# A change to a kernel

A Trainium2 kernel in raw Bass. Each change is traced through the code before it is run; then its result is given, and at the end why.

## The inputs

From the reference program:

~~~python
kernel_name = 'mk_conv_preact_d2_conv_nchw192_r2_4ca40f'
~~~

The reference program's inputs, by name, type and shape:

~~~text
x: float32 [4, 96, 128, 128]
L0_conv_ln_w: float32 [96]
L0_conv_ln_b: float32 [96]
L0_conv_q_w: float32 [96, 96]
L0_conv_q_dw: float32 [96, 1, 3, 3]
L0_conv_kv_w: float32 [48, 96]
L0_conv_kv_dw: float32 [48, 1, 3, 3]
L0_conv_proj_w: float32 [96, 96]
L0_conv_temperature: float32 [8, 1, 1]
L1_conv_w1: float32 [96, 96, 1, 1]
L1_conv_w3: float32 [96, 96, 3, 3]
L1_conv_w5: float32 [96, 96, 5, 5]
L1_conv_wd: float32 [96, 96, 3, 3]
L1_conv_wf: float32 [96, 384, 1, 1]
~~~

## The kernel

This version passes the check below. Parts that the changes do not touch are left out, as marked.

~~~python
from contextlib import ExitStack
import concourse.bass as bass
from concourse import mybir
def build_program(nc, x, ln_w, ln_b, q_w, q_dw, kv_w, kv_dw, proj_w, temperature, w1, w3, w5, wd, wf, out):
    f32, f16, i32 = mybir.dt.float32, mybir.dt.float16, mybir.dt.int32
    ALU = mybir.AluOpType
    ACT = mybir.ActivationFunctionType
    AX = mybir.AxisListType
    B, C, H, W = x.shape
    P = 128
    HEADS, GROUPS = 8, 32
    CG = C // GROUPS
    KV = kv_w.shape[0]
    KC = KV // 2
    HD = C // HEADS
    CO = C + KV
    QK = C + KC
    EPS = 1e-5
    BANK = 512
    AR = BANK // W
    AT = H // AR
    AD = 4
    NP = CO + C
    DC = 6
    DK = CO // DC
    DM = 3 * DC
    BW = 129
    GR = 8
    GS = H // GR
    VP = 32
    SR = 8
    SS = H // SR
    SI = SR + 4
    WP = W + 4
    TAPS = 25
    XP = 2
    XL = SR * W // BANK
    YSCALE = 64.0
    WTOP = 4096.0
    KIND_TAPS = (2, 3, 3)
    KIND_AT = (0, 2, 5)
    TERMS = (((1, None), (3, None)), ((0, None), (2, 1), (4, 3)), ((0, 1), (2, 3), (4, None)))
    FOLD = [t for kind in TERMS for t in kind]
    HR = SR // 2
    HC = W // 2
    ROWS = [HR + t - 1 for t in KIND_TAPS]
    COLS = [HC + t - 1 for t in KIND_TAPS]
    OUTS = HR * HC
    MEM = [(0, 0), (1, 0), (2, 0), (0, 1), (0, 2), (1, 1), (2, 1), (1, 2), (2, 2)]
    TIME = [(0, 0), (0, 1), (0, 2), (1, 0), (2, 0), (1, 1), (1, 2), (2, 1), (2, 2)]
    PSBANK = dict(zip(TIME, (0, 1, 2, 3, 4, 5, 6, 7, 2)))
    AT_EL, PART_END = {}, 0
# ... lines 53 to 55 left out
    WIDE = AT_EL[(0, 1)]
    PLAIN = AT_EL[(1, 1)]
    HALF = (PART_END + 1) // 2
    TWO_ROWS = [(0, True), (2, True), (4, False), (5, True), (7, False)]
    LOWS = {}
# ... lines 61 to 66 left out
                            for rt in range(KIND_AT[rk], KIND_AT[rk] + KIND_TAPS[rk])]
    NLOW = len(TWO_ROWS) + 16
    ctx = ExitStack()
    with ctx:
        def sb(name, shape, dt=f32):
            return ctx.enter_context(nc.sbuf_tensor(name, shape, dt))
        START = 4
        counted = []
        def sem(name):
            counted.append(ctx.enter_context(nc.semaphore(name)))
            return counted[-1]
        def plain_sem(name):
            return ctx.enter_context(nc.semaphore(name))
        X = sb("X", [C, (H + 2 * XP) * W])
        Q = sb("Q", [P, CO, H])
        work = sb("work", [P, 6592])
        W16 = sb("W16", [P, (2 * 64 + NLOW) * C], f16)
        taps16 = lambda k: W16[:, k * 64 * C:(k + 1) * 64 * C].rearrange("p (r x c) -> p r x c", r=8, x=8)
        wh = taps16(0)
        wl = taps16(1)
        wp = W16[:, 2 * 64 * C:].rearrange("p (n c) -> p n c", c=C)
        W32 = W16[0:C].bitcast(f32)
        FOLDED_AT = (2 * 64 + NLOW) * C // 2 - 5 * 5 * C
        folded = W32[:, FOLDED_AT:].rearrange("p (y n) -> p y n", y=5)
        proj = sb("proj", [C, NP])
        V = sb("V", [P, 3, 3 * CO])
        band = sb("band", [P, BW])
        ident = sb("ident", [P, P])
        center = sb("center", [C, C])
        gmean = sb("gmean", [C, C])
        pT = sb("pT", [C, C])
        cbias = sb("cbias", [P, CO])
        stats = sb("stats", [C, AT, 6])
        small = sb("small", [P, 64])
        edge = sb("edge", [C, 4, SS])
        emask = sb("emask", [C, 2, SS])
        vr = sb("vr", [P, AD, AR])
        sd = sb("sd", [P, AD, AR])
        rr = sb("rr", [P, AD, AR])
        epsc = sb("epsc", [P, 1])
        amask = sb("amask", [C, KC])
        tsums = sb("tsums", [C, 4, AT // 2])
        ps = ctx.enter_context(nc.psum_tensor("ps", [P, 8, BANK], f32))
        sq = work[:, 0:2 * AR * C].rearrange("p (i r c) -> p i r c", i=2, r=AR)
        pq = work[:, 768:768 + 2 * AR * CO].rearrange("p (i r c) -> p i r c", i=2, r=AR)
        y1 = work[0:C, 4000:4000 + AD * BANK].rearrange("p (i n) -> p i n", i=AD)
        att = work[:, 0:4 * P]
        mblk = work[:, 4 * P:4 * P + 4 * C].rearrange("p (j c) -> p j c", j=4)
        junk = [work[0:C, a:a + BANK] for a in (900, 900 + BANK)]
        T = work[:, 1940:1940 + 2 * DM * BW].rearrange("p (i m x) -> p i m x", i=2, m=DM)
        vT = work[:, 1940:1940 + AT * P]
        S = work[:, 0:2 * GR * QK].rearrange("p (i r c) -> p i r c", i=2, r=GR)
        vs = work[:, 6040:6040 + 2 * GR * VP].rearrange("p (i r c) -> p i r c", i=2, r=GR)
        Qf = Q[:, :, :].rearrange("p c h -> p (c h)")
        halfs = lambda k: Qf[:, k * HALF:(k + 1) * HALF].bitcast(f16)
        hi = [halfs(i) for i in range(2)]
        hi2 = [halfs(2 + i) for i in range(2)]
        lo = [halfs(4 + i) for i in range(2)]
        low = halfs(6)[0:C]
        y2 = Qf[0:C, 7 * HALF:7 * HALF + SI * WP].rearrange("p (r w) -> p r w", w=WP)
        rsum = Qf[0:C, 7 * HALF + SI * WP:7 * HALF + (SI + ROWS[0]) * WP].rearrange("p (r w) -> p r w", w=WP)
        assert 7 * HALF + (SI + ROWS[0]) * WP <= CO * H
        csum = work[0:C, 0:SI * COLS[0]].rearrange("p (r w) -> p r w", w=COLS[0])
        rcsum = work[0:C, SI * COLS[0]:(SI + ROWS[0]) * COLS[0]].rearrange("p (r w) -> p r w", w=COLS[0])
        ob = work[0:C, 1920:1920 + SR * W]
        mid = [work[0:C, 4000 + i * OUTS:4000 + (i + 1) * OUTS] for i in range(3)]
        part_view = lambda t, part: t[:, AT_EL[part]:AT_EL[part] + ROWS[part[0]] * COLS[part[1]]] \
            .rearrange("p (r w) -> p r w", w=COLS[part[1]])
        def both(t, ck):
            a = AT_EL[1, ck]
            return t[:, a:a + 2 * ROWS[1] * COLS[ck]].rearrange("p (s r w) -> p s r w", s=2, w=COLS[ck])
        def plain_views(t):
            grid = y2.rearrange("p (k s) (j c) -> p c s k j", s=2, c=2)
            return [(both(t[0:C], 1 + c), grid[:, c]) for c in range(2)]
        def sum_views(t):
            grid = rsum.rearrange("p k (j c) -> p c k j", c=2)
            return [(part_view(t[0:C], (0, 1 + c)), grid[:, c]) for c in range(2)] + \
                   [(both(t[0:C], 0), csum.rearrange("p (k s) j -> p s k j", s=2)), (part_view(t[0:C], (0, 0)), rcsum)]
        raw5 = Qf[0:C, 0:2400]
        raw3 = Qf[0:C, 2400:2400 + 864]
        rawd = Qf[0:C, 3264:3264 + 864]
        raw1 = Qf[0:C, 4128:4128 + 96]
        rawf = Qf[0:C, 4224:4224 + 384]
        wfT = Qf[0:C, 4608:4608 + 384].rearrange("p (b c) -> p b c", b=4)
        rawdw = Qf[:, 7392:7392 + 9 * CO].rearrange("p (m d) -> p m d", d=3)
        turned = Qf[:, 5000:5000 + 3 * CO]
        rdiff = work[0:C, 0:4 * 5 * C].rearrange("p (k x c) -> p k x c", k=4, x=5)
        fastrow = [W32[:, a:a + 8 * C].rearrange("p (x c) -> p x c", x=8) for a in (3 * 4 * C, 64 * C)]
        qw = Qf[0:C, 8700:8700 + 96]
        kvw = Qf[0:KV, 8796:8796 + 96]
        pw = Qf[0:C, 8892:8892 + 96]
        wT = Qf[0:C, 9000:9000 + CO]
        wTs = Qf[0:C, 9150:9150 + CO]
        lnbb = Qf[0:C, 9300:9300 + P]
        res = Qf[:, 9500:9500 + 3 * 43].rearrange("p (k i) -> p k i", k=3)
        onesr = Qf[0:1, 9700:9700 + P]
        def col(i, n=C):
            return small[0:n, i:i + 1]
        LNW, LNB, TEMP, MEAN, VAR, MG, DEV, VG, RSTD, SA, SBI, AMAX, POW, WSC, OSC, DIAG, RN, NMX, DEN, RDEN, RES0 = range(21)
        GMAX, FMAX = 25, 26
        def pair(name):
            return [sem(name + "0"), sem(name + "1")]
        s_w = plain_sem("weights_loaded")
        UG = 4
        s_first = [plain_sem("first_rows_loaded%d" % k) for k in range(SS // UG)]
        s_x = pair("rows_loaded")
        s_pool0 = plain_sem("constants_made")
        s_pt = plain_sem("setup_products")
        s_dv = plain_sem("setup_vector_steps")
        s_fold = plain_sem("setup_scalar_steps")
        s_fmax = plain_sem("largest_folded_weights")
        s_V = plain_sem("depthwise_taps_turned")
        s_split = plain_sem("weight_split_steps")
        s_st = sem("image_vector_steps")
        s_pst = sem("image_products")
        s_exp = sem("softmax_exponentials")
        s_y1 = sem("normed_tile")
        s_pa = sem("projected_tile")
        s_sq = sem("squared_tile")
        s_vr = sem("variance_sum")
        s_sd = sem("deviation_of_tile")
        s_rr = sem("rstd_of_tile")
        s_sqrt = sem("square_roots")
        s_pq = sem("scaled_tile")
        s_q = sem("stored_tile")
        s_T = sem("band_matrices")
        s_dw = sem("depthwise_chunk")
        s_qd = sem("stored_chunk")
        s_S = pair("gram_strip")
        s_vs = pair("value_strip")
        s_g = pair("gram_products")
        s_vt = pair("value_transposed")
        s_vc = pair("value_copied")
        s_o = sem("attention_tile")
        s_x1 = sem("x1_tile")
        s_bn = sem("tile_statistics")
        s_xs = sem("x1_tile_sums")
        s_y2 = sem("normed_rows")
        s_rs = sem("row_sums")
        s_sum = sem("all_sums")
        s_h = sem("high_parts")
        s_l = sem("low_parts")
        s_ext = pair("parts_placed")
        s_extlo = pair("low_parts_placed")
        EXT, EXTLO = 4 * 16, 5 * 16
        NPLACES = 24
        s_cv = sem("convolved_part")
        s_m0 = sem("shared_part_copied")
        s_mid = sem("partial_outputs")
        s_res = sem("residual_added")
        s_out = sem("output_written")
        SV = 10
        s_wt = plain_sem("weights_placed")
        NLOADS = 13
        N_RES, N_AMAX, N_GMAX, N_WSC = 7, 8, 10, 14
        N_COPIES = 4
        N_TURNED = 3 * (3 + 2)
        N_SPLIT = 4 + 8 * (8 + 2) + 1
        NPOOL = 22
        N_MEAN, N_VG, N_AFF = 1, 4, 7
        N_DIAG, N_SCALED, N_NMX, N_ATT, N_MBLK = (N_AFF + k for k in (4, 6, 9, 11, 15))
        N_TILES = N_MBLK + 5
        NST, NPST = N_TILES + N_AFF + 4, 6
        block = ctx.enter_context(nc.Block())
        class Steps:
            def __init__(self, s, base=0):
                self.s, self.base, self.n = s, base, 0
            def done(self, ins):
                ins.then_inc(self.s, 1)
                self.n += 1
            def value(self):
                return self.base + self.n
        @block.sync
        def _(sync):
            loads = [
                (qw, q_w), (kvw, kv_w), (pw, proj_w),
                (raw1, w1.rearrange("m c a b -> m (c a b)")),
                (raw3, w3.rearrange("m c a b -> m (c a b)")),
                (raw5, w5.rearrange("m c a b -> m (c a b)")),
                (rawd, wd.rearrange("m c a b -> m (c a b)")),
                (rawf, wf.rearrange("m c a b -> m (c a b)")),
                (col(LNW), ln_w.rearrange("(c o) -> c o", o=1)),
                (col(LNB), ln_b.rearrange("(c o) -> c o", o=1)),
                (col(TEMP), bass.AP(tensor=temperature.tensor, offset=0, ap=[[1, HEADS], [0, HD], [1, 1]])),
                (rawdw[:, 0:3 * C, :].rearrange("p m d -> p (m d)"),
                 bass.AP(tensor=q_dw.tensor, offset=0, ap=[[0, P], [1, 9 * C]])),
                (rawdw[:, 3 * C:3 * CO, :].rearrange("p m d -> p (m d)"),
                 bass.AP(tensor=kv_dw.tensor, offset=0, ap=[[0, P], [1, 9 * KV]])),
            ]
            for s_ in counted:
# ... lines 257 to 260 left out
            def load_rows(image, m, loaded):
                sync.dma_start(X[:, bass.ds(m * SR * W + XP * W, SR * W)] if not isinstance(m, int) else
                               X[:, (m * SR + XP) * W:((m + 1) * SR + XP) * W],
                               x[image, :, m * SR:(m + 1) * SR, :].rearrange("o c h w -> (o c) (h w)")).then_inc(loaded, 16)
# ... lines 265 to 268 left out
            for k, (rt, second) in enumerate(TWO_ROWS):
                for row in range(1 + second):
                    for ct in range(2):
                        q = 2 * row + ct
                        places.append((wp[32 * q:32 * q + 32, k, :], wh[64:C, rt + row, ct, :]))
            for ck in (1, 2):
                for q in range(3):
# ... lines 276 to 280 left out
            def place_low(b, m, i):
                for steps, start, end in ((2, PLAIN, PART_END), (6, 0, PLAIN)):
                    sync.wait_ge(s_h, (b * SS + m) * 6 + steps + START)
                    sync.dma_start(hi2[i][0:C, start:end], hi[i][0:C, start:end]).then_inc(s_ext[i], 16)
                sync.wait_ge(s_l, (b * SS + m) * 6 + 6 + START)
                copies = [(hi[i][C:P], 0, 0, 0, PART_END), (hi2[i][C:P], 32, 0, 0, PART_END),
                          (lo[i][0:32], 64, 0, 0, PART_END), (lo[i][32:64], 64, 1, 0, PART_END - 1),
                          (lo[i][64:96], 64, COLS[0], 0, WIDE), (lo[i][96:P], 64, COLS[0] + 1, 0, WIDE),
                          (lo[i][64:96], 64, 2, WIDE, PART_END - 2)]
                for k, (dst, channel, shift, start, end) in enumerate(copies):
                    sync.dma_start(dst[:, start:end], low[channel:channel + 32, start + shift:end + shift]) \
                        .then_inc(s_ext[i] if k < 2 else s_extlo[i], 16)
            with sync.Fori(0, B) as b:
                place_low(b, 0, 0)
                place_low(b, 1, 1)
                for m in range(SS):
                    i = m % 2
                    with sync.If(b < B - 1):
                        sync.wait_ge(s_res, b * SS + m + 1 + START)
                        sync.wait_ge(s_y2, (b * SS + min(m + 1, SS - 1) + 1) * 3 + START)
                        load_rows(bass.ds((b + 1) % B, 1), m, s_x[i])
                    sync.wait_ge(s_mid, (b * SS + m + 1) * SV + START)
                    sync.dma_start(out[bass.ds(b, 1), :, m * SR:(m + 1) * SR, :].rearrange("o c h w -> (o c) (h w)"),
                                   ob).then_inc(s_out, 16)
                    if m < SS - 2:
# ... lines 306 to 308 left out
        def _(pool):
            n = [0]
            def link(ins):
                n[0] += 1
                ins.then_inc(s_pool0, 1)
                pool.wait_ge(s_pool0, n[0])
# ... lines 315 to 336 left out
            link(pool.affine_select(out=m3[:, 0, :], in_=m3[:, 0, :], compare_op=ALU.is_ge, fill=-1e30, base=C // 2 - 1,
                                    pattern=[[0, KC // 2]], channel_multiplier=-1))
            link(pool.affine_select(out=m3[:, 1, :], in_=m3[:, 1, :], compare_op=ALU.is_ge, fill=-1e30, base=-(C // 2),
                                    pattern=[[0, KC // 2]], channel_multiplier=1))
            link(pool.memset(emask[:], 1.0))
            link(pool.memset(emask[:, 0, 0:1], 0.0))
# ... lines 343 to 362 left out
            def split_weights():
                split = Steps(s_split)
                def step(ins):
                    split.done(ins)
                    pool.wait_ge(s_split, split.value())
# ... lines 368 to 388 left out
                assert split.n == N_SPLIT
            with pool.Fori(0, B) as b:
                with pool.Fori(0, AT // 2) as t2:
                    for i in range(2):
                        pool.wait_ge(s_pq, b * AT + t2 * 2 + i + 1 + START)
                        pool.tensor_tensor(Q[:, :, bass.ds((t2 * 2 + i) * AR, AR)].rearrange("p c r -> p r c"), pq[:, i],
                                           cbias[:].unsqueeze(1).broadcast_to([P, AR, CO]), ALU.add).then_inc(s_q, 1)
                with pool.If(b < 1):
                    pool.wait_ge(s_q, AT + START)
                    split_weights()
                with pool.Fori(0, SS) as m:
                    pool.wait_ge(s_mid, (b * SS + m) * SV + 6 + START)
                    pool.tensor_tensor(ob, ob, X[:, bass.ds(m * SR * W + XP * W, SR * W)], ALU.add).then_inc(s_res, 1)
        @block.tensor
        def _(pe):
            setup = Steps(s_pt)
            mm, tr = nc.tensor.matmul, nc.tensor.transpose
            idc = ident[0:C, 0:C]
            pe.wait_ge(s_w, NLOADS * 16)
# ... lines 408 to 413 left out
            pe.wait_ge(s_dv, 4)
            setup.done(mm(ps[0:C, 2, 0:CO], center[:], wTs, start=True, stop=True))
            setup.done(mm(ps[:, 3, 0:CO], lnbb, wT, start=True, stop=True))
            k3, k5, kd = (a.rearrange("m (c t) -> m c t", c=C) for a in (raw3, raw5, rawd))
            for t in range(TAPS):
# ... lines 419 to 428 left out
                for m, (w, br) in enumerate(terms):
                    last = mm(ps[0:C, (4 + t // 5) % 8, t % 5 * C:(t % 5 + 1) * C], w, wfT[:, br, :],
                              start=m == 0, stop=m == len(terms) - 1)
                if t % 5 == 4:
                    setup.done(last)
            pe.wait_ge(s_dv, N_AMAX)
            setup.done(tr(ps[0:1, 1, 0:C], col(AMAX), idc))
            pe.wait_ge(s_dv, N_GMAX)
            pe.wait_ge(s_fold, N_COPIES)
            setup.done(mm(ps[0:C, 2, 0:1], onesr[0:1, 0:C], small[0:1, GMAX:GMAX + 1], start=True, stop=True))
            pe.wait_ge(s_fold, N_COPIES + 5)
            def keep_warm(bank, count):
                for _ in range(count):
                    mm(ps[:, bank, 0:P], ident[:], ident[:], start=True, stop=True)
            def group_means(st, first):
                pe.wait_ge(s_st, first + N_MEAN + START)
                st.done(mm(ps[0:C, 7, 0:1], gmean[:], col(MEAN), start=True, stop=True))
                keep_warm(0, 4)
                pe.wait_ge(s_st, first + N_VG + START)
                st.done(mm(ps[0:C, 7, 0:1], gmean[:], col(VG), start=True, stop=True))
            with pe.Fori(0, B) as b:
                st = Steps(s_pst, b * NPST)
                pe.wait_ge(s_m0, b * SS + START)
                keep_warm(0, 12)
                group_means(st, b * NST)
                keep_warm(0, 9)
                with pe.Fori(0, AT // AD) as t4:
                    for i in range(AD):
                        n = b * AT + t4 * AD + i
                        pe.wait_ge(s_y1, n + 1 + START)
                        pe.wait_ge(s_pq, n + 1 - AD + START)
                        for r in range(AR):
                            last = mm(ps[:, 2 * i + r // 2, r % 2 * 256:r % 2 * 256 + NP], y1[:, i, r * W:(r + 1) * W],
                                      proj[:], start=True, stop=True)
                        last.then_inc(s_pa, 1)
                pe.wait_ge(s_pq, b * AT + AT - AD + 1 + START)
                keep_warm(0, 27)
                with pe.Fori(0, DK // 2) as k2:
                    for i in range(2):
                        n = b * DK + k2 * 2 + i
                        pe.wait_ge(s_q, (b + 1) * AT + START)
                        pe.wait_ge(s_T, n + 1 + START)
                        pe.wait_ge(s_qd, n - 1 + START)
                        for c in range(DC):
                            o = ps[:, 4 + 2 * i + c // 3, c % 3 * H:(c % 3 + 1) * H]
                            src = Q[:, bass.ds((k2 * 2 + i) * DC + c, 1), :].rearrange("p o h -> p (o h)")
                            mm(o, T[:, i, 3 * c + 1, 0:W], src, start=True, stop=False)
                            mm(o[:, 1:H], T[:, i, 3 * c, 0:W], src[:, 0:H - 1], start=False, stop=False)
                            last = mm(o[:, 0:H - 1], T[:, i, 3 * c + 2, 0:W], src[:, 1:H], start=False, stop=True)
                        last.then_inc(s_dw, 1)
                def gram(g2, first):
                    for i in range(2):
                        n = b * (GS // 2) + g2
                        pe.wait_ge(s_S[i], n + 1 + START)
                        for r in range(GR):
                            last = mm(ps[0:QK, 0, 0:QK], S[:, i, r, :], S[:, i, r, :],
                                      start=first and i == 0 and r == 0, stop=True, skip_group_check=True)
                        last.then_inc(s_g[i], 1)
                        pe.wait_ge(s_vs[i], n + 1 + START)
                        pe.wait_ge(s_vc[i], n + START)
                        for j in range(GR // 4):
                            last = tr(ps[:, 1 + i, j * P:(j + 1) * P],
                                      vs[:, i, 4 * j:4 * j + 4, :].rearrange("p r c -> p (r c)"), ident[:])
                        last.then_inc(s_vt[i], 1)
                gram(0, True)
                with pe.Fori(1, GS // 2) as g2:
                    gram(g2, False)
                keep_warm(4, 7)
                pe.wait_ge(s_st, b * NST + N_SCALED + START)
                st.done(tr(ps[0:QK, 3, 0:QK], att[0:QK, P:P + QK], ident[0:QK, 0:QK]))
                keep_warm(4, 5)
                pe.wait_ge(s_st, b * NST + N_ATT + START)
                st.done(mm(ps[:, 3, 0:C], att[0:C, 3 * P:4 * P], pT[:], start=True, stop=True))
                keep_warm(4, 4)
                with pe.Fori(0, AT // AD) as t4:
                    for i in range(AD):
                        for j in range(2):
                            pe.wait_ge(s_vc[j], (b + 1) * (GS // 2) + START)
                        pe.wait_ge(s_st, b * NST + N_MBLK + START)
                        pe.wait_ge(s_x1, b * AT + t4 * AD + i + 1 - AD + START)
                        for j in range(AR):
                            last = mm(ps[0:C, 4 + i, j * W:(j + 1) * W], mblk[:, j, :],
                                      vT[:, bass.ds((t4 * AD + i) * P, P)], start=True, stop=True)
                        last.then_inc(s_o, 1)
                keep_warm(0, 22)
                group_means(st, b * NST + N_TILES)
                keep_warm(0, 64)
                assert st.n == NPST
                with pe.Fori(0, SS // 2) as m2:
                    for i in range(2):
                        m = b * SS + m2 * 2 + i
                        for q, part in enumerate(TIME):
                            rk, ck = part
                            h, h2, l = (part_view(t[i], part) for t in (hi, hi2, lo))
                            window = lambda t, r_, c_: t[:, r_:r_ + HR, c_:c_ + HC]
                            steps = []
                            for r_ in range(KIND_TAPS[rk]):
                                for c_ in range(KIND_TAPS[ck]):
                                    rt, ct = KIND_AT[rk] + r_, KIND_AT[ck] + c_
                                    steps.append((wh[:, rt, ct, :], window(h, r_, c_)))
                                    steps.append((wl[:, rt, ct, :], window(h2, r_, c_)))
                            for rt, ct, rows, k in LOWS[part]:
                                steps.append((wp[0:rows, k, :], window(l[0:rows], rt - KIND_AT[rk], ct - KIND_AT[ck])))
                            if q == 0:
                                pe.wait_ge(s_wt, NPLACES * 16)
                                pe.wait_ge(s_h, m * 6 + 6 + START)
                                pe.wait_ge(s_ext[i], (b * (SS // 2) + m2 + 1) * EXT + START)
                                pe.wait_ge(s_m0, m + START)
                            elif q == 1:
                                pe.wait_ge(s_mid, m * SV + START)
                            elif q == 8:
                                pe.wait_ge(s_mid, m * SV + 2 + START)
                            for k, (w, src) in enumerate(steps):
                                if q == 0 and k == len(steps) - len(LOWS[part]):
                                    pe.wait_ge(s_extlo[i], (b * (SS // 2) + m2 + 1) * EXTLO + START)
                                last = mm(ps[0:C, PSBANK[part], 0:OUTS], w, src, start=k == 0, stop=k == len(steps) - 1)
                            last.then_inc(s_cv, 1)
        @block.scalar
        def _(act):
# ... lines 548 to 558 left out
            def deviation(products):
                act.wait_ge(s_pst, products + START)
                act.activation(col(RSTD), ps[0:C, 7, 0:1], ACT.Sqrt, bias=epsc[0:C]).then_inc(s_sqrt, 1)
            with act.Fori(0, B) as b:
                deviation(b * NPST + 2)
                act.wait_ge(s_st, b * NST + N_AFF + START)
                def normed(t, i):
                    act.wait_ge(s_pa, b * AT + t + 1 - AD + START)
                    act.activation(y1[:, i, :], X[:, bass.ds(t * BANK + XP * W, BANK)], ACT.Identity,
                                   bias=col(SBI), scale=col(SA)).then_inc(s_y1, 1)
                def squares(t, i):
                    act.wait_ge(s_pa, b * AT + t + 1 + START)
                    act.wait_ge(s_vr, b * AT + t - 1 + START)
                    act.activation(sq[:, i % 2], ps[:, 2 * i:2 * i + 2, :].rearrange("p b (r c) -> p (b r) c", r=2)[:, :, CO:NP],
                                   ACT.Square, scale=float(C) ** -0.5).then_inc(s_sq, 1)
                def deviations(t, i):
                    act.wait_ge(s_vr, b * AT + t + 1 + START)
                    act.activation(sd[:, i, :], vr[:, i, :], ACT.Sqrt, bias=epsc[:]).then_inc(s_sd, 1)
                with act.Fori(0, 1) as t4:
                    for i in range(AD):
                        normed(t4 * AD + i, i)
                with act.Fori(0, AT // AD - 1) as t4:
                    for i in range(AD):
                        squares(t4 * AD + i, i)
                        normed(t4 * AD + AD + i, i)
                        deviations(t4 * AD + i, i)
                for i in range(AD):
                    squares(AT - AD + i, i)
                    deviations(AT - AD + i, i)
                with act.Fori(0, DK // 2) as k2:
                    for i in range(2):
                        act.wait_ge(s_dw, b * DK + k2 * 2 + i + 1 + START)
                        act.activation(Q[:, bass.ds((k2 * 2 + i) * DC, DC), :].rearrange("p (k c) h -> p k (c h)", k=2),
                                       ps[:, 4 + 2 * i:6 + 2 * i, 0:3 * H], ACT.Copy).then_inc(s_qd, 1)
                act.wait_ge(s_qd, (b + 1) * DK + START)
                with act.Fori(0, GS // 2) as g2:
                    n = b * (GS // 2) + g2
                    for i in range(2):
                        act.wait_ge(s_vt[i], n + START)
                        act.activation(vs[:, i, :, 0:KC], Q[:, QK:CO, bass.ds((g2 * 2 + i) * GR, GR)].rearrange("p c r -> p r c"),
                                       ACT.Copy).then_inc(s_vs[i], 1)
                    for i in range(2):
                        act.wait_ge(s_vt[i], n + 1 + START)
                        act.activation(vT[:, bass.ds((g2 * 2 + i) * 2 * P, 2 * P)], ps[:, 1 + i, 0:2 * P], ACT.Copy).then_inc(s_vc[i], 1)
                act.wait_ge(s_st, b * NST + N_DIAG + START)
                act.activation(col(DIAG, QK), col(DIAG, QK), ACT.Sqrt).then_inc(s_sqrt, 1)
                act.wait_ge(s_st, b * NST + N_NMX + START)
                act.activation(att[0:C, 2 * P + 32:2 * P + 32 + KC], att[0:C, 2 * P:2 * P + KC], ACT.Exp, bias=col(NMX),
                               accum_out=col(DEN)).then_inc(s_exp, 1)
                with act.Fori(0, AT // 2) as t2:
                    act.wait_ge(s_x1, b * AT + t2 * 2 + 1 + START)
                    xt = X[:, bass.ds(t2 * 2 * BANK + XP * W, BANK)]
                    act.wait_ge(s_xs, (b * (AT // 2) + t2) * 2 - 1 + START)
                    act.activation(junk[0], xt, ACT.Copy, scale=1.0 / BANK,
                                   accum_out=tsums[:, 0, bass.ds(t2, 1)]).then_inc(s_xs, 1)
                    act.wait_ge(s_xs, (b * (AT // 2) + t2) * 2 + START)
                    act.activation(junk[1], xt, ACT.Square, bias=col(MEAN), scale=-1.0,
                                   accum_out=tsums[:, 1, bass.ds(t2, 1)]).then_inc(s_xs, 1)
                deviation(b * NPST + 6)
                def prepare(m, i, gate):
# ... lines 619 to 622 left out
                    for lo_, hi_, bias, scale in ((2, SI - 2, col(SBI), col(SA)),
                                                  (0, 2, edge[:, 1, bass.ds(m, 1)], edge[:, 0, bass.ds(m, 1)]),
                                                  (SI - 2, SI, edge[:, 3, bass.ds(m, 1)], edge[:, 2, bass.ds(m, 1)])):
                        if lo_ == 0:
                            act.wait_ge(s_st, (b + 1) * NST + START)
                        act.activation(y2[:, lo_:hi_, 2:2 + W],
                                       X[:, bass.ds(m * SR * W + lo_ * W, (hi_ - lo_) * W)].rearrange("p (r w) -> p r w", w=W),
                                       ACT.Identity, bias=bias, scale=scale).then_inc(s_y2, 1)
                    act.wait_ge(s_y2, n * 3 + 3 + START)
# ... lines 632 to 638 left out
                def shared(m, q, dst):
                    act.wait_ge(s_cv, (b * SS + m) * 9 + q + 1 + START)
                    act.wait_ge(s_mid, (b * SS + m) * SV + START)
                    act.activation(dst, ps[0:C, PSBANK[TIME[q]], 0:OUTS], ACT.Copy, scale=col(OSC)).then_inc(s_m0, 1)
                prepare(0, 0, False)
                prepare(1, 1, False)
                with act.Fori(0, SS // 2 - 1) as m2:
                    for i in range(2):
                        shared(m2 * 2 + i, 0, mid[0])
                        prepare(m2 * 2 + 2 + i, i, True)
                for i in range(2):
                    shared(SS - 2 + i, 0, mid[0])
        @block.vector
        def _(dve):
            v = nc.vector
            setup = Steps(s_dv)
            def link(steps, ins):
                steps.done(ins)
                dve.wait_ge(steps.s, steps.value())
# ... lines 658 to 667 left out
            def statistics(m):
                for k in range(XL):
                    v.bn_stats(stats[:, bass.ds(m * XL + k, 1), :].rearrange("p o s -> p (o s)"),
                               X[:, bass.ds((m * XL + k) * BANK + XP * W, BANK)]).then_inc(s_bn, 1)
            def first_statistics(k):
                dve.wait_ge(s_first[k], UG * 16)
                with dve.Fori(k * UG, (k + 1) * UG) as m:
                    statistics(m)
            for k in range(SS // UG - 1):
                first_statistics(k)
            dve.wait_ge(s_pt, 14)
            for k in range(5):
                v.tensor_reduce(small[0:C, FMAX + k:FMAX + k + 1], ps[0:C, (4 + k) % 8, 0:5 * C], AX.X, ALU.max,
                                apply_absolute_value=True).then_inc(s_fmax, 1)
            dve.wait_ge(s_fmax, 5)
            link(setup, v.tensor_reduce(col(AMAX), small[0:C, FMAX:FMAX + 5], AX.X, ALU.max))
# ... lines 684 to 692 left out
            link(setup, v.tensor_scalar(col(WSC), col(WSC), WTOP, None, ALU.mult))
            assert setup.n == N_WSC
            link(setup, v.tensor_scalar(col(OSC), col(POW), 1.0 / (WTOP * YSCALE), None, ALU.mult))
            first_statistics(SS // UG - 1)
            def affine(st, pst, root, tiles, scale):
                dve.wait_ge(s_bn, tiles + START)
                v.memset(col(MG), 0.0)
                link(st, v.bn_aggr(small[0:C, MEAN:MEAN + 2], stats[:].rearrange("p t s -> p (t s)")))
                dve.wait_ge(s_pst, pst + 1 + START)
                link(st, v.tensor_copy(col(MG), ps[0:C, 7, 0:1]))
                link(st, v.tensor_tensor(col(DEV), col(MEAN), col(MG), ALU.subtract))
                link(st, v.scalar_tensor_tensor(col(VG), col(DEV), col(DEV), col(VAR), ALU.mult, ALU.add))
                dve.wait_ge(s_sqrt, root + START)
                link(st, v.reciprocal(col(RSTD), col(RSTD)))
                link(st, v.tensor_scalar(col(SA), col(RSTD), scale, None, ALU.mult))
                st.done(v.scalar_tensor_tensor(col(SBI), col(MG), -1.0, col(SA), ALU.mult, ALU.mult))
            with dve.Fori(0, B) as b:
                st = Steps(s_st, b * NST + START)
                affine(st, b * NPST, b * 3 + 1, b * 3 * AT // 2 + AT, 1.0)
                def variances(t, i):
                    dve.wait_ge(s_sq, b * AT + t + 1 + START)
                    v.tensor_reduce(vr[:, i, :], sq[:, i % 2], AX.X, ALU.add).then_inc(s_vr, 1)
                def scaled(t, i):
                    n = b * AT + t
                    dve.wait_ge(s_sd, n + 1 + START)
                    v.reciprocal(rr[:, i, :], sd[:, i, :]).then_inc(s_rr, 1)
                    dve.wait_ge(s_rr, n + 1 + START)
                    dve.wait_ge(s_q, n - 1 + START)
                    v.tensor_tensor(pq[:, i % 2], ps[:, 2 * i:2 * i + 2, :].rearrange("p b (r c) -> p (b r) c", r=2)[:, :, 0:CO],
                                    rr[:, i, :].unsqueeze(2).broadcast_to([P, AR, CO]), ALU.mult).then_inc(s_pq, 1)
                variances(0, 0)
                with dve.Fori(0, AT // AD - 1) as t4:
                    for i in range(AD):
                        variances(t4 * AD + i + 1, (i + 1) % AD)
                        scaled(t4 * AD + i, i)
                for i in range(AD):
                    if i < AD - 1:
                        variances(AT - AD + i + 1, i + 1)
                    scaled(AT - AD + i, i)
                with dve.Fori(0, DK // 2) as k2:
                    for i in range(2):
                        dve.wait_ge(s_dw, b * DK + k2 * 2 + i - 1 + START)
                        dve.wait_ge(s_out, b * SS * 16 + START)
                        dve.wait_ge(s_V, N_TURNED)
                        taps = V[:, :, bass.ds((k2 * 2 + i) * DM, DM)].rearrange("p j m -> p m j").unsqueeze(2)
                        mask = band[:].rearrange("p (i j) -> p i j", j=3).unsqueeze(1)
                        v.tensor_tensor(T[:, i].rearrange("p m (i j) -> p m i j", j=3),
                                        taps.broadcast_to([P, DM, BW // 3, 3]), mask.broadcast_to([P, DM, BW // 3, 3]),
                                        ALU.mult).then_inc(s_T, 1)
                dve.wait_ge(s_qd, (b + 1) * DK + START)
                dve.wait_ge(s_split, N_SPLIT)
                v.memset(vs[:, :, :, KC:VP], 0.0)
                with dve.Fori(0, GS // 2) as g2:
                    for i in range(2):
                        dve.wait_ge(s_g[i], b * (GS // 2) + g2 + START)
                        v.tensor_copy(S[:, i], Q[:, 0:QK, bass.ds((g2 * 2 + i) * GR, GR)].rearrange("p c r -> p r c")).then_inc(s_S[i], 1)
                dve.wait_ge(s_g[0], (b + 1) * (GS // 2) + START)
                v.memset(att[:, 3 * P:4 * P], 0.0)
                v.memset(mblk, 0.0)
                dve.wait_ge(s_g[1], (b + 1) * (GS // 2) + START)
                link(st, v.tensor_copy(att[0:QK, 0:QK], ps[0:QK, 0, 0:QK]))
                link(st, v.tensor_tensor(att[0:QK, P:P + QK], att[0:QK, 0:QK], ident[0:QK, 0:QK], ALU.mult))
                link(st, v.tensor_reduce(col(DIAG, QK), att[0:QK, P:P + QK], AX.X, ALU.add))
                link(st, v.tensor_scalar(col(DIAG, QK), col(DIAG, QK), 1e-24, None, ALU.max))
                dve.wait_ge(s_sqrt, b * 3 + 2 + START)
                link(st, v.reciprocal(col(RN, QK), col(DIAG, QK)))
                link(st, v.tensor_scalar(att[0:QK, P:P + QK], att[0:QK, 0:QK], col(RN, QK), None, ALU.mult))
                dve.wait_ge(s_pst, b * NPST + 3 + START)
                logits = att[0:C, 2 * P:2 * P + KC]
                link(st, v.tensor_scalar(logits, ps[0:C, 3, C:QK], col(RN), col(TEMP), ALU.mult, ALU.mult))
                link(st, v.tensor_tensor(logits, logits, amask[:], ALU.add))
                link(st, v.tensor_reduce(col(NMX), logits, AX.X, ALU.max, negate=True))
                dve.wait_ge(s_exp, b + 1 + START)
                link(st, v.reciprocal(col(RDEN), col(DEN)))
                link(st, v.tensor_scalar(att[0:C, 3 * P:4 * P].rearrange("p (j c) -> p j c", j=4)[:, :, 0:KC],
                                         att[0:C, 2 * P + 32:2 * P + 32 + KC].unsqueeze(1).broadcast_to([C, 4, KC]),
                                         col(RDEN), None, ALU.mult))
                dve.wait_ge(s_pst, b * NPST + 4 + START)
                for j in range(AR):
                    st.done(v.tensor_copy(mblk[VP * j:VP * (j + 1), j, :], ps[VP * j:VP * (j + 1), 3, 0:C]))
                with dve.Fori(0, AT // AD) as t4:
                    for i in range(AD):
                        t = t4 * AD + i
                        xt = X[:, bass.ds(t * BANK + XP * W, BANK)]
                        dve.wait_ge(s_o, b * AT + t + 1 + START)
                        v.tensor_tensor(xt, ps[0:C, 4 + i, :], xt, ALU.add).then_inc(s_x1, 1)
                        if i % 2 == 1:
                            dve.wait_ge(s_x1, b * AT + t + 1 + START)
                            v.bn_stats(stats[:, bass.ds(t, 1), :].rearrange("p o s -> p (o s)"), xt).then_inc(s_bn, 1)
                even = stats[:].rearrange("p (t s) (h f) -> p s f t h", s=2, h=2)[:, 0]
                twice = lambda a: a.unsqueeze(2).broadcast_to([C, AT // 2, 2])
                v.memset(y2[:, :, 0:2], 0.0)
                v.memset(y2[:, :, 2 + W:WP], 0.0)
                dve.wait_ge(s_xs, (b + 1) * AT + START)
                v.memset(col(MG), 0.0)
                link(st, v.tensor_copy(even[:, 1], twice(tsums[:, 0])))
                link(st, v.tensor_scalar(tsums[:, 2], tsums[:, 0], col(MEAN), None, ALU.subtract))
                link(st, v.scalar_tensor_tensor(tsums[:, 3], tsums[:, 2], -float(BANK), tsums[:, 2], ALU.mult, ALU.mult))
                link(st, v.tensor_tensor(tsums[:, 3], tsums[:, 3], tsums[:, 1], ALU.add))
                link(st, v.tensor_scalar(even[:, 2], twice(tsums[:, 3]), 0.5, None, ALU.mult))
                affine(st, b * NPST + 4, b * 3 + 3, (b + 1) * 3 * AT // 2, YSCALE)
                dve.wait_ge(s_st, st.value())
                for k in range(4):
                    st.done(v.tensor_scalar(edge[:, k, :], emask[:, k // 2, :], col(SA if k % 2 == 0 else SBI), None, ALU.mult))
                assert st.n == NST, st.n
                def sums(m):
                    n = b * SS + m
                    dve.wait_ge(s_y2, n * 3 + 3 + START)
                    dve.wait_ge(s_h, n * 6 + START)
                    v.tensor_tensor(rsum, y2[:, 1:SI - 1:2, :], y2[:, 2:SI:2, :], ALU.add).then_inc(s_rs, 1)
                    v.tensor_tensor(csum, y2[:, :, 1:WP - 1:2], y2[:, :, 2:WP:2], ALU.add).then_inc(s_sum, 1)
                    dve.wait_ge(s_rs, n + 1 + START)
                    v.tensor_tensor(rcsum, rsum[:, :, 1:WP - 1:2], rsum[:, :, 2:WP:2], ALU.add).then_inc(s_sum, 1)
                def lows(m, i, m2):
                    n = b * SS + m
                    dve.wait_ge(s_ext[1 - i], (b * (SS // 2) + m2) * EXT + START)
                    dve.wait_ge(s_extlo[1 - i], (b * (SS // 2) + m2) * EXTLO + START)
                    dve.wait_ge(s_sum, n * 2 + 2 + START)
                    views = zip(plain_views(low) + sum_views(low), plain_views(hi[i]) + sum_views(hi[i]))
                    for k, ((dst, src), (high, _)) in enumerate(views):
                        dve.wait_ge(s_h, n * 6 + k + 1 + START)
                        v.tensor_tensor(dst, src, high, ALU.subtract).then_inc(s_l, 1)
# ... lines 815 to 830 left out
                def final(m):
                    n = b * SS + m
                    quarter = ob.rearrange("p (k s j c) -> p s c k j", s=2, j=HC, c=2)
                    dve.wait_ge(s_res, n + 1 + START)
                    for s_ in range(2):
                        for c in range(2):
                            q = 5 + 2 * s_ + c
                            dve.wait_ge(s_cv, n * 9 + q + 1 + START)
                            v.scalar_tensor_tensor(quarter[:, s_, c], ps[0:C, PSBANK[TIME[q]], 0:OUTS].rearrange("p (k j) -> p k j", j=HC),
                                                   col(OSC), quarter[:, s_, c], ALU.mult, ALU.add).then_inc(s_mid, 1)
                def next_statistics(m, i, count):
                    with dve.If(b < B - 1):
                        dve.wait_ge(s_x[i], (b * (SS // 2) + count) * 16 + START)
                        statistics(m)
                def unit_pair(m2, first):
                    for i in range(2):
                        m = m2 * 2 + i
                        partial(m)
                        sums(m + 2)
                        if not (first and i == 0):
                            next_statistics(m - 1, 1 - i, m2 + i)
                        final(m)
                        lows(m + 2, i, m2 + 1 + i)
# ... lines 854 to 856 left out
                lows(1, 1, 1)
                unit_pair(0, True)
                with dve.Fori(1, SS // 2 - 1) as m2:
                    unit_pair(m2, False)
                for i in range(2):
                    m = SS - 2 + i
# ... lines 863 to 866 left out
_INS = ['x', 'L0_conv_ln_w', 'L0_conv_ln_b', 'L0_conv_q_w', 'L0_conv_q_dw', 'L0_conv_kv_w', 'L0_conv_kv_dw',
        'L0_conv_proj_w', 'L0_conv_temperature', 'L1_conv_w1', 'L1_conv_w3', 'L1_conv_w5', 'L1_conv_wd', 'L1_conv_wf']
def kernel(**inputs):
    import numpy as _np
    import concourse.bacc as _bacc
    from concourse import mybir as _mybir
    from concourse.bass_utils import run_bass_kernel_spmd as _run
    nc = _bacc.Bacc("TRN2", target_bir_lowering=False, num_devices=1)
    arrays, args = {}, []
    for name in _INS:
        a = _np.ascontiguousarray(inputs[name])
        arrays[f"in_{name}_dram"] = a
        args.append(nc.dram_tensor(f"in_{name}_dram", a.shape, _mybir.dt.from_np(a.dtype), kind="ExternalInput").ap())
    shape = inputs['x'].shape
    args.append(nc.dram_tensor("out_0_dram", shape, _mybir.dt.float32, kind="ExternalOutput").ap())
# ... lines 882 to 885 left out
~~~

## The check

Each version is built for the chip and then run in the instruction-level simulator with its race detector on. The run must end, and the outputs must be finite and agree with the reference within bounds. A version can fail by a data race, a semaphore race, a deadlock, NaN or inf, wrong values, a read of memory that it has not written, or a refusal by the build. The simulator fills memory that was never written with NaN and refuses most reads of bytes that still belong to an earlier tile. The race detector takes semaphore waits and drains, with what follows from them, as order. Queue order serves between TensorE's matmuls and transposes, except in the row-tile case below; on another engine it does not order a compute instruction's write after an earlier compute instruction's read, whatever the distance. It also counts as data races, when nothing orders them, two engines on one PSUM bank and 32-partition quadrant, reads included; two matmuls from different row tiles of one tiling mode into one bank and quadrant; and two Pool instructions in which different Q7 cores both read or both write the same 16 partitions, the cores being counted from each operand's start partition. A wait on an engine's compute instruction covers its earlier compute instructions. Most reads of SBUF or PSUM bytes last written under another tensor's name are refused, padding included.

## Change 1, to the kernel above

~~~diff
--- before.py
+++ after.py
@@ -115,7 +115,6 @@
         junk = [work[0:C, a:a + BANK] for a in (900, 900 + BANK)]
         T = work[:, 1940:1940 + 2 * DM * BW].rearrange("p (i m x) -> p i m x", i=2, m=DM)
         vT = work[:, 1940:1940 + AT * P]
-        S = work[:, 0:2 * GR * QK].rearrange("p (i r c) -> p i r c", i=2, r=GR)
         vs = work[:, 6040:6040 + 2 * GR * VP].rearrange("p (i r c) -> p i r c", i=2, r=GR)
         Qf = Q[:, :, :].rearrange("p c h -> p (c h)")
         halfs = lambda k: Qf[:, k * HALF:(k + 1) * HALF].bitcast(f16)
@@ -192,8 +191,8 @@
         s_T = sem("band_matrices")
         s_dw = sem("depthwise_chunk")
         s_qd = sem("stored_chunk")
-        s_S = pair("gram_strip")
         s_vs = pair("value_strip")
+        s_vz = sem("value_padding_cleared")
         s_g = pair("gram_products")
         s_vt = pair("value_transposed")
         s_vc = pair("value_copied")
@@ -479,9 +478,9 @@
                 def gram(g2, first):
                     for i in range(2):
                         n = b * (GS // 2) + g2
-                        pe.wait_ge(s_S[i], n + 1 + START)
                         for r in range(GR):
-                            last = mm(ps[0:QK, 0, 0:QK], S[:, i, r, :], S[:, i, r, :],
+                            row = Q[:, 0:QK, (g2 * 2 + i) * GR + r]
+                            last = mm(ps[0:QK, 0, 0:QK], row, row,
                                       start=first and i == 0 and r == 0, stop=True, skip_group_check=True)
                         last.then_inc(s_g[i], 1)
                         pe.wait_ge(s_vs[i], n + 1 + START)
@@ -490,9 +489,10 @@
                             last = tr(ps[:, 1 + i, j * P:(j + 1) * P],
                                       vs[:, i, 4 * j:4 * j + 4, :].rearrange("p r c -> p (r c)"), ident[:])
                         last.then_inc(s_vt[i], 1)
-                gram(0, True)
-                with pe.Fori(1, GS // 2) as g2:
-                    gram(g2, False)
+                pe.wait_ge(s_qd, (b + 1) * DK + START)
+                pe.wait_ge(s_vz, b + 1 + START)
+                for g2 in range(GS // 2):
+                    gram(g2, g2 == 0)
                 keep_warm(4, 7)
                 pe.wait_ge(s_st, b * NST + N_SCALED + START)
                 st.done(tr(ps[0:QK, 3, 0:QK], att[0:QK, P:P + QK], ident[0:QK, 0:QK]))
@@ -741,11 +741,7 @@
                                         ALU.mult).then_inc(s_T, 1)
                 dve.wait_ge(s_qd, (b + 1) * DK + START)
                 dve.wait_ge(s_split, N_SPLIT)
-                v.memset(vs[:, :, :, KC:VP], 0.0)
-                with dve.Fori(0, GS // 2) as g2:
-                    for i in range(2):
-                        dve.wait_ge(s_g[i], b * (GS // 2) + g2 + START)
-                        v.tensor_copy(S[:, i], Q[:, 0:QK, bass.ds((g2 * 2 + i) * GR, GR)].rearrange("p c r -> p r c")).then_inc(s_S[i], 1)
+                v.memset(vs[:, :, :, KC:VP], 0.0).then_inc(s_vz, 1)
                 dve.wait_ge(s_g[0], (b + 1) * (GS // 2) + START)
                 v.memset(att[:, 3 * P:4 * P], 0.0)
                 v.memset(mblk, 0.0)
~~~

### Trace

1. The diff, hunk by hunk.
- The view `S` over `work[:, 0:2*GR*QK]` goes.
- `s_S` goes and `s_vz = sem(...)` arrives, so it joins `counted`.
- In `gram`, the wait on `s_S[i]` goes. Both matmul operands become `row = Q[:, 0:QK, (g2*2+i)*GR + r]`, and the output stays `ps[0:QK, 0, 0:QK]`.
- Before the strips come two PE waits, on `s_qd` and on `s_vz`. The Fori becomes a Python loop.
- On VectorE, the `vs` padding memset increments `s_vz`. The copy loop and its waits on `s_g[i]` go.

2. Sizes. The 96-wide weight views and `raw5` of 2400 give C = 96. The sizes of `rawdw` and `T` fit CO = 144, so KV = 48, KC = 24, QK = 120, DK = 24. With W = H = 128, AR = 4, AT = 32 and GS = 16, so g2 runs 0..7. The old `S` took 1920 columns of `work`. No buffer grows.

3. Does `row` hold the same numbers? The old copy read `Q[:, 0:QK, ds((g2*2+i)*8, 8)]` and turned it to "p r c", so `S[:, i, r, c]` was `Q[:, c, (g2*2+i)*8+r]`. At g2=0, i=0, r=0 the column is 0. At g2=3, i=1, r=5 it is 61. At g2=7, i=1, r=7 it is 127, the last column. The integers drop the last dim and leave [128, 120] with element step 128, inside row 144*128 = 18432. The values match.

4. Is the operand legal? It starts at partition 0, takes 128 partitions from dim 0 and has one later step within the same partition's row. It is fp32 SBUF, aligned to 4 bytes. The stationary width is 120 of 128 and the moving width 120 of 512. TensorE reads SBUF. The Trainium skill's SBUF page asks that partitions come from dim 0 and that starts match the element size, and both hold. A 512-byte step costs speed, not values.

5. Who writes Q before the first gram read? ScalarE does: `act.activation(Q[:, bass.ds(...DC)...` with `.then_inc(s_qd, 1)`, 24 times an image. PE waits for `(b+1)*24 + 4`, which is 28 for image 0 and 52 for image 1, one increment per chunk. All 144 channels are then stored. Pool's earlier writes precede the depthwise matmuls through `pe.wait_ge(s_q, (b+1)*AT + START)`. The read after write is closed.

6. Could something overwrite Q while gram still reads it? VectorE used to be the reader, so its own waits now have to cover PE.
- VectorE's first later write into Q memory is `v.memset(y2[:, :, 0:2], 0.0)`. It follows `dve.wait_ge(s_g[1], (b+1)*8 + START)`, met only by the last matmul of g2=7, i=1. That wait covers every earlier PE instruction, so all 128 gram reads are behind it.
- ScalarE writes y2 and high parts in `prepare`, after `deviation(b*NPST + 6)`. That waits for PE's sixth counted product, issued well after gram. Part of `prepare` is left out, but it sits behind that wait.
- Sync's copies into `hi2` wait on `s_h`, later again.
- Pool writes Q for the next image only after that image's `s_pq`, which follows PE projection work.
- During the strips ScalarE only reads Q channels 120..143.
Nothing is left to overlap.

7. The vs padding. PE transposes all 32 columns, and 24..31 come from the VectorE memset. Formerly `s_S` carried that order. Now the memset increments `s_vz` once per image and PE waits for `b+1+4`: 5, then 6. ScalarE fills columns 0..23 under `s_vs[i]`, still waited for. Could the memset hit the region while it is T (1940..6584)? VectorE first waits for `s_qd` 24(b+1), so every depthwise matmul is finished. The next image's memset comes after the same kind of wait, with the old transposes long done. That dependency is restored in full.

8. What went with the deleted VectorE loop? Its waits guarded reuse of `S[:, i]`, which no longer exists. Region 0..1920 of `work` is next used by the `att` and `mblk` memsets. For image 0, `dve.wait_ge(s_split, N_SPLIT)` is kept in front of them. The body of `split_weights` is partly left out, but its completion is still awaited. Pool's reads of `pq` end before `s_q` reaches its count, which PE awaits before the depthwise work, and `s_qd` brings that to VectorE. VectorE's own reads of `sq` precede `s_vr`; ScalarE waits for that, increments `s_sd`, and VectorE waits for it. Write after read has a semaphore path.

9. PSUM. Gram uses bank 0, whose last reader is tile 28's `scaled`, covered by `s_pq`. Transposes use banks 1 and 2; all tile readers are covered by `s_q`, and ScalarE's copies out by `s_vc[i]` at `n + START`. `keep_warm(4, 7)` writes bank 4, last read by ScalarE's final depthwise copies. Removing `s_S` would expose this if nothing replaced it, but PE's new `s_qd` wait covers those reads. VectorE reads bank 0 only after the last `s_g[1]`. No two engines share a bank and quadrant at once.

10. Accumulation flags. `first` is `g2 == 0`, so `start=True` occurs only at g2=0, i=0, r=0 inside each traced b body; 127 matmuls follow without it. Transposes between them go to banks 1 and 2, and the zero region of a clear is one bank, by the Trainium skill's PSUM page. The sum order is unchanged.

11. Deadlock and counts. VectorE needs `s_qd` and `s_split`, then gives `s_vz`, then waits for `s_g`. PE needs `s_qd` and `s_vz`, then gives `s_g`. ScalarE gives `s_vs` from `s_qd` and `s_vt`. In the printed lines, Pool's split needs only `s_q`. There is no cycle. `s_g[0]` and `s_g[1]` each rise 8 an image, matching the waits.

12. Semaphore races. Only VectorE raises `s_vz`, after any starting offset; the next raise follows PE's earlier wait through `s_g`. The lines treating `counted` are left out, but they iterate over the list the new name enters. Unrolling makes about 160 PE instructions with b-dependent waits; sync already unrolls m with such waits.

13. Forecast. The riskiest new access is PE reading Q directly, closed in front by `s_qd` and behind by `s_g[1]` before the y2 memset. The padding is closed by `s_vz`. No fault was found, so the version is expected to pass; the small remaining risk is in left-out lines.

Verdict before the run: it passes the check (chance of passing: 92 in 100).

### Result

The version passed the check. It also gave the right result on a Trainium2 chip.

## Why change 1 passed

A near version failed with a data race:

~~~text
RaceCondition: Single-core race (core 0)
READ(work) without proper synchronization with prior op WRITE(work) which is DVE instruction #181, but this READ is only synchronized with DVE instructions through #180.
Prior Instruction I-3715 : DVE Memset wait:S[weight_split_steps]>=85 out=[dt.float32@work_set+6064:[[6592, 128], [32, 16], [1, 8]]] mode=Const constant=0 
[cut]
~~~

From that version to this one:

~~~diff
--- before.py
+++ after.py
@@ -193,4 +193,5 @@
         s_qd = sem("stored_chunk")
         s_vs = pair("value_strip")
+        s_vz = sem("value_padding_cleared")
         s_g = pair("gram_products")
         s_vt = pair("value_transposed")
@@ -490,4 +491,5 @@
                         last.then_inc(s_vt[i], 1)
                 pe.wait_ge(s_qd, (b + 1) * DK + START)
+                pe.wait_ge(s_vz, b + 1 + START)
                 for g2 in range(GS // 2):
                     gram(g2, g2 == 0)
@@ -740,5 +742,5 @@
                 dve.wait_ge(s_qd, (b + 1) * DK + START)
                 dve.wait_ge(s_split, N_SPLIT)
-                v.memset(vs[:, :, :, KC:VP], 0.0)
+                v.memset(vs[:, :, :, KC:VP], 0.0).then_inc(s_vz, 1)
                 dve.wait_ge(s_g[0], (b + 1) * (GS // 2) + START)
                 v.memset(att[:, 3 * P:4 * P], 0.0)
~~~

The riskiest spot is the `vs` padding. The transposes read `vs[:, i, 4 * j:4 * j + 4, :]`, all 32 columns, of which ScalarE writes only `0:KC`, that is 0..23. VectorE clears 24..31.

In the kernel before the change, PE's wait on `s_S[i]` was met only by VectorE copies issued behind the memset, so it covered the memset too. Removing the copies removes that path; `s_vs[i]` covers only ScalarE's part.

The near version had `s_qd` but no `s_vz`. Its message blames the memset at `work_set+6064`, which is 6040 + 24, with 16 rows of 8 elements, waiting for 85 = 4 + 80 + 1 split steps. The read was synchronised only through DVE #180, one short of the memset, #181. The printed part of the message does not name the reader. The repair gives the new wait to PE alone, and in the printed code PE reads these columns as `vs` only in the transposes. This version adds `.then_inc(s_vz, 1)` and `pe.wait_ge(s_vz, b + 1 + START)`, which close it.

The other new access, PE reading `Q`, starts after the wait for all 24 chunks of `s_qd` and ends before VectorE's wait on `s_g[1]`, ahead of the `y2` memsets. The deciding rule comes from the message and the stated check: a cross-engine read needs a wait covering the write. The Trainium skill's architecture page likewise says engines synchronise only through semaphores. The chip result was also right.

The trace in hindsight. The forecast was right, and step 7 decided it: the padding's order had come from `s_S` and is restored by `s_vz`. Steps 5 and 6 close the direct `Q` reads.

Step 9 has one false claim: "Removing `s_S` would expose this if nothing replaced it". The `keep_warm(4, 7)` call follows waits on `s_vs[i]`, whose ScalarE activations come after all the depthwise copies from bank 4. Those retained waits already protect it.

Step 11's "Pool's split needs only `s_q`" rests on the partly omitted `split_weights`; steps 6, 8 and 12 also touch left-out lines. The pass settles, for this build, the doubts about the strided operand, the unrolled loop and the unseen lines.

To carry over. When a copy loop and its semaphore are removed from a raw Bass kernel, list every earlier instruction on that engine which the consumer's wait also covered, such as a padding memset, and find a remaining wait for each.
